# A change to a kernel

A Trainium2 kernel in raw Bass. Each change is traced through the code before it is run; then its result is given, and at the end why.

## The inputs

From the reference program:

~~~python
kernel_name = 'mk_dlrm_tower_d1_rec_r8_3e640b'
~~~

The reference program's inputs, by name, type and shape:

~~~text
dense_ctx: float32 [2048, 16]
ids: int32 [2048, 32]
tbl_0: float32 [1250, 64]
tbl_1: float32 [1250, 64]
tbl_2: float32 [1000, 64]
tbl_3: float32 [12500, 64]
tbl_4: float32 [125000, 64]
tbl_5: float32 [1250, 64]
tbl_6: float32 [1000, 64]
tbl_7: float32 [1250, 64]
tbl_8: float32 [1250, 64]
tbl_9: float32 [125000, 64]
tbl_10: float32 [1000, 64]
tbl_11: float32 [12500, 64]
tbl_12: float32 [1000, 64]
tbl_13: float32 [1000, 64]
tbl_14: float32 [125000, 64]
tbl_15: float32 [1000, 64]
tbl_16: float32 [1000, 64]
tbl_17: float32 [12500, 64]
tbl_18: float32 [1250, 64]
tbl_19: float32 [1000, 64]
tbl_20: float32 [12500, 64]
tbl_21: float32 [1000, 64]
tbl_22: float32 [1250, 64]
tbl_23: float32 [1000, 64]
tbl_24: float32 [1000, 64]
tbl_25: float32 [1000, 64]
tbl_26: float32 [1250, 64]
tbl_27: float32 [1250, 64]
tbl_28: float32 [12500, 64]
tbl_29: float32 [12500, 64]
tbl_30: float32 [1000, 64]
tbl_31: float32 [1000, 64]
W_top1: float32 [512, 512]
b_top1: float32 [512]
W_top2: float32 [512, 256]
b_top2: float32 [256]
W_top3: float32 [256, 1]
L0_rec_kernel: float32 [64, 496, 64]
~~~

## The kernel

This version passes the check below.

~~~python
from contextlib import ExitStack
import numpy as np
import concourse.bass as bass
from concourse import mybir
F32 = mybir.dt.float32
F32R = mybir.dt.float32r
I32 = mybir.dt.int32
U32 = mybir.dt.uint32
ALU = mybir.AluOpType
ACT = mybir.ActivationFunctionType
BATCH, FIELDS, DIM, DENSE = 2048, 32, 64, 16
H1, H2 = 512, 256
PAIRS = FIELDS * (FIELDS - 1) // 2
PHASES = FIELDS // 2
N = 256
SUBS = N // 128
TILES = BATCH // N
K_COLS = PAIRS * DIM
PIECE = 1024
PIECES = K_COLS // PIECE
K_LOADS = (PIECES + 1) // 2
Z_BLOCKS = (PAIRS + DENSE) // 128
H1_BLOCKS, H2_BLOCKS = H1 // 128, H2 // 128
MLP_STEPS = H1_BLOCKS + H2_BLOCKS + 1
MLP_AT = {n + 1: n for n in range(MLP_STEPS)}
STAGE_SLOTS = 8
MOVING_SLOTS = 4
T_SLOTS = 2
PROD_SLOTS = 4
SUM_LAG = 3
K_SLOTS = 5
def plan():
    k_order, at = [], {}
    for m in range(PHASES):
        at[(2 * m, 2 * m + 1)] = len(k_order) * DIM
        k_order.append((2 * m, 2 * m + 1))
        for k in ([m - 1] if m % 2 else []) + list(range(m - m % 2)):
            for c in (2 * m, 2 * m + 1):
                for r in (2 * k, 2 * k + 1):
                    at[(r, c)] = len(k_order) * DIM
                    k_order.append((r, c))
    items = []
    for m in range(PHASES):
        if m % 2:
            chunks = [(at[(2 * m - 2, c)], 2 * DIM, c) for c in (2 * m, 2 * m + 1)]
            chunks += [(at[(2 * n, 2 * n + 1)], DIM, 2 * n + 1) for n in (m - 1, m)]
            items.append({"m": m, "k": m - 1, "tail": m // 2, "chunks": chunks})
        for k in range(0, m - 1, 2):
            chunks = [(at[(2 * kk, c)], 2 * DIM, c) for kk in (k, k + 1) for c in (2 * m, 2 * m + 1)]
            items.append({"m": m, "k": k, "tail": None, "chunks": chunks})
    def pair_row(r, c):
        return r * (FIELDS - 1) - r * (r - 1) // 2 + c - r - 1
    z_rows = [None] * (PAIRS + DENSE)
    per_bank = 2 * len(items) // Z_BLOCKS
    for i, item in enumerate(items):
        bank, s = divmod(i, per_bank)
        for q, (_, columns, c) in enumerate(item["chunks"]):
            row = 128 * (2 * bank + s % 2) + 32 * q + 2 * (s // 2)
            if columns == DIM:
                z_rows[row] = pair_row(c - 1, c)
                z_rows[row + 1] = PAIRS + 2 * item["tail"] + q - 2
            else:
                k = item["k"] + (q // 2 if item["tail"] is None else 0)
                z_rows[row] = pair_row(2 * k, c)
                z_rows[row + 1] = pair_row(2 * k + 1, c)
    assert sorted(z_rows) == list(range(PAIRS + DENSE))
    return [pair_row(r, c) for r, c in k_order], items, z_rows
HALVES = (slice(0, 64), slice(64, 128))
K_ORDER, ITEM_LIST, Z_ROWS = plan()
ITEMS = len(ITEM_LIST)
Z_BANKS = Z_BLOCKS // 2
ITEMS_PER_BANK = ITEMS // Z_BANKS
FIRST_ITEM = [next(i for i, x in enumerate(ITEM_LIST) if x["m"] >= m) for m in range(PHASES)]
LAST_ITEM = [max(i for i, x in enumerate(ITEM_LIST) if m in {c // 2 for _, _, c in x["chunks"]})
             for m in range(PHASES)]
LAST_USE = [max(i for i, x in enumerate(ITEM_LIST) if k in (x["k"], x["k"] + 1))
            for k in range(PHASES)]
TAIL_ITEM = [i for i, x in enumerate(ITEM_LIST) if x["tail"] is not None]
EARLY = 4
PREPARE = {i: [] for i in range(ITEMS + 1)}
for _p in range(EARLY, PHASES):
    PREPARE[max(LAST_ITEM[_p - MOVING_SLOTS] + 1, FIRST_ITEM[_p] - 6, 2 * _p - 7)].append((0, _p))
for _p in range(EARLY - 1):
    PREPARE[FIRST_ITEM[PHASES - 1] + 2 + 2 * _p].append((1, _p))
PREPARE[ITEMS].append((1, EARLY - 1))
FIRST_EARLY = 2
PREPARE_FIRST = {i: [] for i in range(ITEMS + 1)}
for _p in range(FIRST_EARLY, PHASES):
    PREPARE_FIRST[max(LAST_ITEM[_p - MOVING_SLOTS] + 1 if _p >= MOVING_SLOTS else 0,
                      FIRST_ITEM[_p] - min(6, _p // 2))].append((0, _p))
for _i in PREPARE:
    PREPARE_FIRST[_i] += [x for x in PREPARE[_i] if x[0]]
def last_piece(i):
    return max(col + width - 1 for col, width, _ in ITEM_LIST[i]["chunks"]) // PIECE
K_LEAD = 14
K_AHEAD = 3
K_EARLY = {-2: 5, -1: 3, 0: 1, FIRST_ITEM[2]: 2, FIRST_ITEM[3]: 2, FIRST_ITEM[4]: 1,
           FIRST_ITEM[5]: 1, FIRST_ITEM[6]: 1, FIRST_ITEM[7]: 1}
K_LOWER_AT = {i: [] for i in range(-2, ITEMS)}
_place = [i for i, n in K_EARLY.items() for _ in range(n)]
for _piece in range(len(_place), PIECES):
    _first = next(i for i in range(ITEMS) if last_piece(i) >= _piece)
    _place.append(max(_place[-1], _first - K_LEAD))
K_UPPER_AT = {i: [] for i in range(-2, ITEMS)}
for _piece in range(PIECES):
    K_LOWER_AT[_place[_piece]].append(_piece)
    K_UPPER_AT[_place[max(0, _piece - K_AHEAD)]].append(_piece)
K_POOL_AT = {7 + n: [piece] for n, piece in enumerate(range(12, PIECES - 3, 2))}
K_POOL_AT[PHASES - 1] = [PIECES - 3, PIECES - 1]
POOL_PIECES = [piece for pieces in K_POOL_AT.values() for piece in pieces]
assert not any(piece % 2 for piece in POOL_PIECES)
def pool_prepares(last):
    return sum(piece <= last for piece in POOL_PIECES)
def wait_count(engine, semaphore, count):
    if isinstance(count, int) and count <= 0:
        return
    engine.wait_ge(semaphore, count)
def dlrm_tower(nc, ids, tables, kernel, w1, b1, w2, b2, w3, dense, sel_in, ident_in, y_out):
    ctx = ExitStack()
    with ctx:
        def sb(name, shape, dt=F32):
            return ctx.enter_context(nc.sbuf_tensor(name, shape, dt))
        def sem(name):
            return ctx.enter_context(nc.semaphore(name))
        def prod_slot(i):
            return prod[:, i // 2 % (PROD_SLOTS // 2), :, i % 2, :]
        k_halves = sb("k_halves", [128, K_COLS], F32R)
        stage = sb("stage", [128, STAGE_SLOTS, SUBS, 2 * DIM])
        e_t = sb("e_t", [128, PHASES, N])
        moving = sb("moving", [128, MOVING_SLOTS, 2, 2, N], F32R)
        prod = sb("prod", [128, PROD_SLOTS // 2, 4, 2, N])
        k_raw = sb("k_raw", [128, K_SLOTS - 1, PIECE])
        w1_sb = k_raw[:, 0:2, :].rearrange("p a (b n) -> p (a b) n", n=H1)
        w2_sb = k_raw[:, 2].rearrange("p (b n) -> p b n", n=H2)
        z_sb = sb("z_sb", [128, Z_BLOCKS, N])
        h1_sb = sb("h1_sb", [128, H1_BLOCKS, N])
        k_slot = [k_raw[:, s, :] for s in range(K_SLOTS - 1)] + [h1_sb[:].rearrange("p b n -> p (b n)")]
        y_sb = h1_sb[0:1, 0, :]
        h2_sb = sb("h2_sb", [128, H2_BLOCKS, N])
        w3_sb = sb("w3_sb", [128, H2_BLOCKS])
        b1_sb = sb("b1_sb", [128, H1_BLOCKS])
        b2_sb = sb("b2_sb", [128, H2_BLOCKS])
        sel = sb("sel", [128, 94])
        ident = sb("ident", [128, 128])
        idx = sb("idx", [128, 2, 32], I32)
        t_ps = ctx.enter_context(nc.psum_tensor("t_ps", [128, T_SLOTS, 4, N], F32))
        z_ps = ctx.enter_context(nc.psum_tensor("z_ps", [128, Z_BANKS, 2, N], F32))
        e_ps = ctx.enter_context(nc.psum_tensor("e_ps", [128, 512], F32))
        mlp_ps = ctx.enter_context(nc.psum_tensor("mlp_ps", [128, 512], F32))
        ident_loaded = sem("ident_loaded")
        sel_loaded = sem("sel_loaded")
        mlp_weights_loaded = sem("mlp_weights_loaded")
        k_loaded = [sem(f"k_loaded{s}") for s in range(K_SLOTS)]
        k_rounded = sem("k_rounded")
        k_prepared = sem("k_prepared")
        k_prepared_pool = sem("k_prepared_pool")
        idx_loaded = [sem(f"idx_loaded{h}") for h in range(2)]
        first_idx_loaded = sem("first_idx_loaded")
        gathered = [sem(f"gathered{s}") for s in range(STAGE_SLOTS)]
        transposed = sem("transposed")
        upper_ready = sem("upper_ready")
        lower_ready = sem("lower_ready")
        moving_ready = sem("moving_ready")
        dense_loaded = [sem(f"dense_loaded{s}") for s in range(2)]
        half_formed = sem("half_formed")
        half_multiplied = sem("half_multiplied")
        items_summed = sem("items_summed")
        z_stored = sem("z_stored")
        mlp_formed = sem("mlp_formed")
        mlp_stored = sem("mlp_stored")
        y_written = sem("y_written")
        slots_granted = sem("slots_granted")
        def all_tiles(engine, tile):
            tile(0, True, False)
            with engine.Fori(1, TILES - 1) as t:
                tile(t, False, False)
            tile(TILES - 1, False, True)
        def wait_for_k(engine, piece):
            engine.wait_ge(k_prepared, piece + 1 - pool_prepares(piece))
            wait_count(engine, k_prepared_pool, pool_prepares(piece))
        def k_lower(tensor_tensor, prepared, piece):
            here, there = HALVES[piece % 2], HALVES[1 - piece % 2]
            cols = slice(piece * PIECE, (piece + 1) * PIECE)
            tensor_tensor(k_halves[there, cols], k_slot[piece // 2 % K_SLOTS][here],
                          k_halves[here, cols], ALU.subtract).then_inc(prepared, 1)
        block = ctx.enter_context(nc.Block())
        @block.gpsimd
        def _(pool):
            half_pairs = PHASES // 2
            def load_idx(t, half):
                for s in range(STAGE_SLOTS):
                    wait_count(pool, gathered[s], (t * 2 + half - 1) * 64)
                pool.dma_start(idx[:, half, :], ids[t, half]).then_inc(idx_loaded[half], 16)
            def tile(t, first, last):
                for p in range(PHASES):
                    half = p // half_pairs
                    if p % half_pairs == 0:
                        if first and half == 0:
                            pool.wait_ge(first_idx_loaded, 16)
                        else:
                            pool.wait_ge(idx_loaded[half], (t + half) * 16)
                    wait_count(pool, transposed, t * PHASES + p - STAGE_SLOTS + 1)
                    pool.sem_inc(slots_granted, 1)
                    for field in range(2):
                        for sub in range(SUBS):
                            column = (p % half_pairs) * 4 + 2 * field + sub
                            pool.indirect_dma_start(
                                stage[:, p % STAGE_SLOTS, sub, field * DIM:(field + 1) * DIM], None,
                                tables[2 * p + field],
                                bass.IndirectOffsetOnAxis(
                                    ap=idx[:, half, column:column + 1].bitcast(U32), axis=0),
                            ).then_inc(gathered[p % STAGE_SLOTS], 16)
                    if p == half_pairs - 1:
                        load_idx(t, 1)
                    if first:
                        for piece in K_POOL_AT.get(p, []):
                            pool.wait_ge(k_rounded, piece + 1)
                            k_lower(nc.gpsimd.tensor_tensor, k_prepared_pool, piece)
                    if p == PHASES - 1 and not last:
                        load_idx(t + 1, 0)
            all_tiles(pool, tile)
        @block.sync
        def _(sp):
            def load_k(load):
                if load >= K_SLOTS:
                    wait_for_k(sp, 2 * (load - K_SLOTS) + 1)
                partitions = 128 if 2 * load + 1 < PIECES else 64
                sp.dma_start(k_slot[load % K_SLOTS][0:partitions], kernel[load, 0:partitions]
                             ).then_inc(k_loaded[load % K_SLOTS], 16)
            def after_piece(piece):
                if piece % 2 and piece // 2 + K_SLOTS < K_LOADS:
                    load_k(piece // 2 + K_SLOTS)
                if piece == PIECES - 1:
                    wait_for_k(sp, piece)
                    for to, source in ((w1_sb, w1), (w2_sb, w2), (w3_sb[:], w3), (b1_sb[:], b1),
                                       (b2_sb[:], b2)):
                        sp.dma_start(to, source).then_inc(mlp_weights_loaded, 16)
            def load_dense(t, tail):
                i = TAIL_ITEM[tail]
                wait_count(sp, items_summed, t * ITEMS + i - PROD_SLOTS + 1)
                sp.dma_start(prod_slot(i)[DIM:DIM + 1, 2:4, :], dense[t, tail]
                             ).then_inc(dense_loaded[tail % 2], 16)
            def tile(t, first, last):
                for i in range(ITEMS):
                    if first:
                        for piece in K_LOWER_AT[i]:
                            after_piece(piece)
                    if i + 1 in TAIL_ITEM:
                        load_dense(t, TAIL_ITEM.index(i + 1))
                if not last:
                    load_dense(t + 1, 0)
            sp.dma_start(ident[:], ident_in).then_inc(ident_loaded, 16)
            load_k(0)
            load_k(1)
            sp.dma_start(sel[:], sel_in).then_inc(sel_loaded, 16)
            for load in range(2, K_SLOTS):
                load_k(load)
            load_dense(0, 0)
            for piece in K_LOWER_AT[-2] + K_LOWER_AT[-1]:
                after_piece(piece)
            all_tiles(sp, tile)
        @block.tensor
        def _(pe):
            def transpose_pair(t, p):
                g = t * PHASES + p
                uses = 2 * t + p // STAGE_SLOTS + 1
                pe.wait_ge(gathered[p % STAGE_SLOTS], uses * 64)
                wait_count(pe, upper_ready, g)
                for sub in range(SUBS):
                    last = nc.tensor.transpose(e_ps[:, sub * 128:(sub + 1) * 128],
                                               stage[:, p % STAGE_SLOTS, sub, :], ident[:])
                last.then_inc(transposed, 1)
            def form(t, i, first):
                item = ITEM_LIST[i]
                if first:
                    wait_for_k(pe, last_piece(i))
                pe.wait_ge(moving_ready, t * PHASES + item["m"] + 1)
                for q, (col, width, c) in enumerate(item["chunks"]):
                    if q % 2 == 0:
                        wait_count(pe, half_multiplied, 2 * (t * ITEMS + i - T_SLOTS) + q // 2 + 1)
                    for half in range(2):
                        last = nc.tensor.matmul(
                            t_ps[0:width, i % T_SLOTS, q, :], k_halves[:, col:col + width],
                            moving[:, (c // 2) % MOVING_SLOTS, c % 2, half, :],
                            start=(half == 0), stop=(half == 1))
                    if q % 2:
                        last.then_inc(half_formed, 1)
            def sum_two(t, i):
                bank, s = divmod(i, ITEMS_PER_BANK)
                selector = slice(30 - s, 62 - s)
                start, stop = s == 0, s == ITEMS_PER_BANK - 2
                two = prod[:, i // 2 % (PROD_SLOTS // 2)]
                pe.wait_ge(half_multiplied, 2 * (t * ITEMS + i + 2))
                tails = [ITEM_LIST[i + j]["tail"] for j in range(2)]
                for tail in tails:
                    if tail is not None:
                        pe.wait_ge(dense_loaded[tail % 2],
                                   (t * (len(TAIL_ITEM) // 2) + tail // 2 + 1) * 16)
                if start:
                    wait_count(pe, z_stored, (t - 1) * Z_BANKS + bank + 1)
                for q in range(4):
                    if q < 2 or tails == [None, None]:
                        last = nc.tensor.matmul(z_ps[32 * q:32 * q + 32, bank], sel[:, selector],
                                                two[:, q], start=start, stop=stop)
                        continue
                    out = z_ps[32 * q:32 * q + 32, bank]
                    if start:
                        nc.tensor.matmul(out.rearrange("p j (a n) -> p (j a) n", n=128), sel[:, 62:94],
                                         ident[:].unsqueeze(1).to_broadcast([128, 2 * SUBS, 128]),
                                         start=True, stop=False)
                    for j, tail in enumerate(tails):
                        rows = 128 if tail is None else DIM + 1
                        last = nc.tensor.matmul(out[:, j, :], sel[0:rows, selector],
                                                two[0:rows, q, j, :], start=False,
                                                stop=stop and j == 1)
                last.then_inc(items_summed, 2)
            def mlp_step(t, n, final=False):
                if n == 0:
                    pe.wait_ge(mlp_weights_loaded, 5 * 16)
                    pe.wait_ge(z_stored, (t + 1) * Z_BANKS)
                elif final:
                    stored = n if n in (H1_BLOCKS, MLP_STEPS - 1) else n - 1
                    wait_count(pe, mlp_stored, t * MLP_STEPS + stored)
                else:
                    pe.wait_ge(mlp_stored, t * MLP_STEPS + n)
                ps = e_ps if final and n % 2 else mlp_ps
                if n < H1_BLOCKS:
                    out, source, blocks = ps[:, 0:N], z_sb, Z_BLOCKS
                    weights = w1_sb[:, :, n * 128:(n + 1) * 128]
                elif n < MLP_STEPS - 1:
                    j = n - H1_BLOCKS
                    out, source, blocks = ps[:, 0:N], h1_sb, H1_BLOCKS
                    weights = w2_sb[:, :, j * 128:(j + 1) * 128]
                else:
                    out, source, blocks = ps[0:1, 0:N], h2_sb, H2_BLOCKS
                    weights = w3_sb[:].unsqueeze(2)
                for b in range(blocks):
                    last = nc.tensor.matmul(out, weights[:, b, :], source[:, b, :], start=(b == 0),
                                            stop=(b == blocks - 1))
                last.then_inc(mlp_formed, 1)
            def tile(t, first, last):
                for i in range(ITEMS + 1):
                    for ahead, p in (PREPARE_FIRST if first else PREPARE)[i]:
                        if not (last and ahead):
                            transpose_pair(t + ahead, p)
                    if i < ITEMS:
                        form(t, i, first)
                        if i == 0 and not first:
                            sum_two(t - 1, ITEMS - 2)
                        elif i % 2 and i > 1:
                            sum_two(t, i - SUM_LAG)
                        if i in MLP_AT and not first:
                            mlp_step(t - 1, MLP_AT[i])
            pe.wait_ge(ident_loaded, 16)
            for p in range(FIRST_EARLY):
                transpose_pair(0, p)
            pe.wait_ge(sel_loaded, 16)
            all_tiles(pe, tile)
            sum_two(TILES - 1, ITEMS - 2)
            pe.wait_ge(upper_ready, TILES * PHASES)
            for n in range(MLP_STEPS):
                mlp_step(TILES - 1, n, final=True)
        @block.vector
        def _(dve):
            def prepare_k(i):
                for piece in K_LOWER_AT[i]:
                    if piece not in POOL_PIECES:
                        dve.wait_ge(k_rounded, piece + 1)
                        k_lower(nc.vector.tensor_tensor, k_prepared, piece)
            def e_lower(t, p):
                dve.wait_ge(upper_ready, t * PHASES + p + 1)
                for field, here in enumerate(HALVES):
                    done = nc.vector.tensor_tensor(
                        moving[here, p % MOVING_SLOTS, field, 1, :], e_t[here, p, :],
                        moving[here, p % MOVING_SLOTS, field, 0, :], ALU.subtract)
                done.then_inc(lower_ready, 1)
            def multiply(t, i):
                item = ITEM_LIST[i]
                k, slot, target = item["k"], i % T_SLOTS, prod_slot(i)
                wait_count(dve, items_summed, t * ITEMS + i - PROD_SLOTS + 1)
                for h in range(2):
                    dve.wait_ge(half_formed, 2 * (t * ITEMS + i) + h + 1)
                    if h == 0 or item["tail"] is None:
                        nc.vector.tensor_tensor(
                            target[:, 2 * h:2 * h + 2, :], t_ps[:, slot, 2 * h:2 * h + 2, :],
                            e_t[:, k + h:k + h + 1, :].to_broadcast([128, 2, N]), ALU.mult
                        ).then_inc(half_multiplied, 1)
                    else:
                        nc.vector.tensor_tensor(
                            target[0:DIM, 2:4, :], t_ps[0:DIM, slot, 2:4, :], e_t[0:DIM, k:k + 2, :],
                            ALU.mult).then_inc(half_multiplied, 1)
            def prepare(t, i, first, last):
                for ahead, p in (PREPARE_FIRST if first else PREPARE)[i]:
                    if not (last and ahead):
                        e_lower(t + ahead, p)
            def tile(t, first, last):
                for i in range(ITEMS):
                    if first:
                        prepare(t, i, first, last)
                        prepare_k(i)
                    multiply(t, i)
                    if not first:
                        prepare(t, i, first, last)
                prepare(t, ITEMS, first, last)
            for p in range(FIRST_EARLY):
                prepare_k(p - FIRST_EARLY)
                e_lower(0, p)
            all_tiles(dve, tile)
        @block.scalar
        def _(act):
            def k_upper(piece):
                load = piece // 2
                act.wait_ge(k_loaded[load % K_SLOTS], (load // K_SLOTS + 1) * 16)
                here = HALVES[piece % 2]
                nc.scalar.copy(k_halves[here, piece * PIECE:(piece + 1) * PIECE],
                               k_slot[load % K_SLOTS][here]).then_inc(k_rounded, 1)
            def e_upper(t, p):
                act.wait_ge(transposed, t * PHASES + p + 1)
                if not isinstance(t, int) or t > 0:
                    act.wait_ge(half_multiplied, 2 * ((t - 1) * ITEMS + LAST_USE[p] + 1))
                nc.scalar.copy(e_t[:, p, :], e_ps[:, 0:N])
                before = t if p >= MOVING_SLOTS else t - 1
                wait_count(act, half_formed, 2 * (before * ITEMS + LAST_ITEM[p - MOVING_SLOTS] + 1))
                for field, here in enumerate(HALVES):
                    done = nc.scalar.copy(moving[here, p % MOVING_SLOTS, field, 0, :],
                                          e_ps[here, 0:N])
                done.then_inc(upper_ready, 1)
            def e_across(t, p):
                act.wait_ge(lower_ready, t * PHASES + p + 1)
                for field, here in enumerate(HALVES):
                    done = nc.scalar.copy(moving[HALVES[1 - field], p % MOVING_SLOTS, field],
                                          moving[here, p % MOVING_SLOTS, field])
                done.then_inc(moving_ready, 1)
            def store_z(t, bank):
                act.wait_ge(items_summed, t * ITEMS + (bank + 1) * ITEMS_PER_BANK)
                nc.scalar.copy(z_sb[:, 2 * bank:2 * bank + 2, :], z_ps[:, bank]).then_inc(z_stored, 1)
            def mlp_step(t, n, final=False):
                act.wait_ge(mlp_formed, t * MLP_STEPS + n + 1)
                ps = e_ps if final and n % 2 else mlp_ps
                if n < H1_BLOCKS:
                    nc.scalar.activation(h1_sb[:, n, :], ps[:, 0:N], ACT.Relu,
                                         bias=b1_sb[:, n:n + 1]).then_inc(mlp_stored, 1)
                elif n < MLP_STEPS - 1:
                    j = n - H1_BLOCKS
                    nc.scalar.activation(h2_sb[:, j, :], ps[:, 0:N], ACT.Relu,
                                         bias=b2_sb[:, j:j + 1]).then_inc(mlp_stored, 1)
                else:
                    nc.scalar.copy(y_sb, ps[0:1, 0:N]).then_inc(mlp_stored, 1)
                    act.wait_ge(mlp_stored, (t + 1) * MLP_STEPS)
                    act.dma_start(y_out[t], y_sb).then_inc(y_written, 16)
            def tile(t, first, last):
                waiting = []
                for i in range(ITEMS + 1):
                    now = [(t + ahead, p) for ahead, p in (PREPARE_FIRST if first else PREPARE)[i]
                           if not (last and ahead)]
                    for which in now:
                        e_upper(*which)
                        if first and i < ITEMS:
                            e_across(*which)
                    bank, s = divmod(i - SUM_LAG + 1, ITEMS_PER_BANK)
                    if s == 0 and bank > 0:
                        store_z(t, bank - 1)
                    if i == ITEMS and not last:
                        store_z(t, Z_BANKS - 1)
                    for which in waiting:
                        e_across(*which)
                    waiting = [] if first and i < ITEMS else now
                    if first and i < ITEMS:
                        for piece in K_UPPER_AT[i]:
                            k_upper(piece)
                    if i in MLP_AT and not first:
                        mlp_step(t - 1, MLP_AT[i])
                for which in waiting:
                    e_across(*which)
                if not first:
                    act.wait_ge(y_written, t * 16)
            act.dma_start(idx[:, 0, :], ids[0, 0]).then_inc(first_idx_loaded, 16)
            for p in range(FIRST_EARLY):
                for piece in K_UPPER_AT[p - FIRST_EARLY]:
                    k_upper(piece)
                e_upper(0, p)
                e_across(0, p)
            all_tiles(act, tile)
            store_z(TILES - 1, Z_BANKS - 1)
            for n in range(MLP_STEPS):
                mlp_step(TILES - 1, n, final=True)
            act.wait_ge(y_written, TILES * 16)
def kernel(**inputs):
    import concourse.bacc as bacc
    from concourse.bass_utils import run_bass_kernel_spmd
    nc = bacc.Bacc("TRN2", target_bir_lowering=False, num_devices=1)
    arrays = {}
    def give(name, array):
        array = np.ascontiguousarray(array)
        arrays[name] = array
        return nc.dram_tensor(name, array.shape, mybir.dt.from_np(array.dtype),
                              kind="ExternalInput").ap()
    ids = np.asarray(inputs["ids"]).reshape(TILES, SUBS, 128, 2, PHASES // 2, 2)
    ids = give("ids_in", ids.transpose(0, 3, 2, 4, 5, 1).reshape(TILES, 2, 128, 32))
    tables = [give(f"table_{f}", inputs[f"tbl_{f}"]) for f in range(FIELDS)]
    k = np.asarray(inputs["L0_rec_kernel"])[:, K_ORDER, :].reshape(DIM, PIECES, PIECE)
    k = np.concatenate([k, k[:, :2 * K_LOADS - PIECES]], axis=1).transpose(1, 0, 2)
    k = give("kernel_in", k.reshape(K_LOADS, 2 * DIM, PIECE))
    w1 = give("w1_in", np.asarray(inputs["W_top1"])[Z_ROWS].reshape(Z_BLOCKS, 128, H1).transpose(1, 0, 2))
    b1 = give("b1_in", np.asarray(inputs["b_top1"]).reshape(H1_BLOCKS, 128).T)
    w2 = give("w2_in", np.asarray(inputs["W_top2"]).reshape(H1_BLOCKS, 128, H2).transpose(1, 0, 2))
    b2 = give("b2_in", np.asarray(inputs["b_top2"]).reshape(H2_BLOCKS, 128).T)
    w3 = give("w3_in", np.asarray(inputs["W_top3"]).reshape(H2_BLOCKS, 128).T)
    dense = np.asarray(inputs["dense_ctx"]).reshape(TILES, N, DENSE // 2, 2)
    dense = give("dense_in", dense.transpose(0, 2, 3, 1).reshape(TILES, DENSE // 2, 1, 2, N))
    sel = np.zeros((128, 94), np.float32)
    sel[0:64, 30] = 1.0
    sel[64:128, 31] = 1.0
    sel = give("sel_in", sel)
    ident = give("ident_in", np.eye(128, dtype=np.float32))
    y = nc.dram_tensor("y_out", (TILES, 1, N), F32, kind="ExternalOutput").ap()
    dlrm_tower(nc, ids, tables, k, w1, b1, w2, b2, w3, dense, sel, ident, y)
    result = run_bass_kernel_spmd(nc, [arrays], core_ids=[0])
    return result.results[0]["y_out"].reshape(BATCH, 1)
~~~

## The check

Each version is built for the chip and then run in the instruction-level simulator with its race detector on. The run must end, and the outputs must be finite and agree with the reference within bounds. A version can fail by a data race, a semaphore race, a deadlock, NaN or inf, wrong values, a read of memory that it has not written, or a refusal by the build. The simulator fills memory that was never written with NaN and refuses most reads of bytes that still belong to an earlier tile.

## Change 1, to the kernel above

~~~diff
--- before.py
+++ after.py
@@ -22,13 +22,13 @@
 Z_BLOCKS = (PAIRS + DENSE) // 128
 H1_BLOCKS, H2_BLOCKS = H1 // 128, H2 // 128
 MLP_STEPS = H1_BLOCKS + H2_BLOCKS + 1
-MLP_AT = {n + 1: n for n in range(MLP_STEPS)}
-STAGE_SLOTS = 8
+MLP_AT = {n + 2: n for n in range(MLP_STEPS)}
+STAGE_SLOTS = 4
 MOVING_SLOTS = 4
 T_SLOTS = 2
-PROD_SLOTS = 4
-SUM_LAG = 3
-K_SLOTS = 5
+PROD_SLOTS = 6
+SUM_LAG = 5
+K_SLOTS = 4
 def plan():
     k_order, at = [], {}
     for m in range(PHASES):
@@ -189,7 +189,7 @@
             half_pairs = PHASES // 2
             def load_idx(t, half):
                 for s in range(STAGE_SLOTS):
-                    wait_count(pool, gathered[s], (t * 2 + half - 1) * 64)
+                    wait_count(pool, gathered[s], (t * 2 + half - 1) * (half_pairs // STAGE_SLOTS) * 64)
                 pool.dma_start(idx[:, half, :], ids[t, half]).then_inc(idx_loaded[half], 16)
             def tile(t, first, last):
                 for p in range(PHASES):
@@ -263,7 +263,7 @@
         def _(pe):
             def transpose_pair(t, p):
                 g = t * PHASES + p
-                uses = 2 * t + p // STAGE_SLOTS + 1
+                uses = t * (PHASES // STAGE_SLOTS) + p // STAGE_SLOTS + 1
                 pe.wait_ge(gathered[p % STAGE_SLOTS], uses * 64)
                 wait_count(pe, upper_ready, g)
                 for sub in range(SUBS):
@@ -345,10 +345,12 @@
                             transpose_pair(t + ahead, p)
                     if i < ITEMS:
                         form(t, i, first)
-                        if i == 0 and not first:
+                        if i % 4 == 1 and i > 1:
+                            sum_two(t, i - SUM_LAG)
+                            sum_two(t, i - SUM_LAG + 2)
+                        elif i == 1 and not first:
+                            sum_two(t - 1, ITEMS - 4)
                             sum_two(t - 1, ITEMS - 2)
-                        elif i % 2 and i > 1:
-                            sum_two(t, i - SUM_LAG)
                         if i in MLP_AT and not first:
                             mlp_step(t - 1, MLP_AT[i])
             pe.wait_ge(ident_loaded, 16)
@@ -356,6 +358,7 @@
                 transpose_pair(0, p)
             pe.wait_ge(sel_loaded, 16)
             all_tiles(pe, tile)
+            sum_two(TILES - 1, ITEMS - 4)
             sum_two(TILES - 1, ITEMS - 2)
             pe.wait_ge(upper_ready, TILES * PHASES)
             for n in range(MLP_STEPS):
@@ -457,14 +460,17 @@
                         e_upper(*which)
                         if first and i < ITEMS:
                             e_across(*which)
-                    bank, s = divmod(i - SUM_LAG + 1, ITEMS_PER_BANK)
+                    bank, s = divmod(i - 2, ITEMS_PER_BANK)
                     if s == 0 and bank > 0:
                         store_z(t, bank - 1)
-                    if i == ITEMS and not last:
-                        store_z(t, Z_BANKS - 1)
                     for which in waiting:
                         e_across(*which)
                     waiting = [] if first and i < ITEMS else now
+                    if i == ITEMS and not last:
+                        for which in waiting:
+                            e_across(*which)
+                        waiting = []
+                        store_z(t, Z_BANKS - 1)
                     if first and i < ITEMS:
                         for piece in K_UPPER_AT[i]:
                             k_upper(piece)
~~~

### Trace

1. Hunks in order.
- Constants: `MLP_AT` moves to n+2. `STAGE_SLOTS` goes 8→4 (`stage`, `gathered`), `PROD_SLOTS` 4→6 (`prod`), `SUM_LAG` 3→5, `K_SLOTS` 5→4 (`k_raw`, `k_slot`, `k_loaded`).
- `load_idx`: the `gathered` threshold is scaled by `half_pairs // STAGE_SLOTS`.
- `transpose_pair`: `uses` is rewritten for the slot count.
- PE `tile`: sums come two pairs at a time at `i % 4 == 1`; the previous tile's last two pairs are summed at i = 1.
- PE end: an extra `sum_two(TILES - 1, ITEMS - 4)`.
- ACT `tile`: `store_z` timing becomes `i - 2`; pending `e_across` runs before the final `store_z`.

2. Sizes. The items per m are 1,1,2,2,3,3,4,4,5,5,6,6,7,7,8 for m = 1..15, so ITEMS = 64, Z_BANKS = 2, ITEMS_PER_BANK = 32, TILES = 8, PIECES = 31, K_LOADS = 16. Per partition `prod` grows 8192 bytes, `stage` shrinks 4096 and `k_raw` shrinks 4096: net zero. `w1_sb` takes `k_raw[:, 0:2]` and `w2_sb` takes `k_raw[:, 2]`; three raw slots remain, so both views exist. `k_slot[3]` is the `h1_sb` view of 4·256 = 1024 columns, which equals PIECE. No space or shape fault.

3. Do the gather counts match four slots? Each slot serves 4 phases per tile. `uses` for p = 13 is 4t + 3 + 1 = 4t + 4, correct. `load_idx(t, 1)` waits for (2t)·2·64 = 4t·64, all gathers of earlier tiles. `load_idx(t + 1, 0)` waits for (4t + 2)·64, the first half of tile t. A slot's next use is issued only after `wait_count(pool, transposed, t * PHASES + p - STAGE_SLOTS + 1)`, so only one use per slot is in flight and no later increments can fill an earlier count. Closed.

4. Can the K path deadlock in tile 0 with four slots? Load L waits for piece 2(L−4)+1. ACT rounds pieces 0..7 before `e_upper(0, 0)`, from loads 0..3. Loads 4 and 5 need pieces 1 and 3, which DVE lowers in `prepare_k(-2)`. Load 6 needs piece 5 and load 7 piece 7, lowered in `prepare_k(-1)`. Load 8 is needed by ACT at i = 4 (piece 16) and requires piece 9, lowered at i = 1. Load 10 is needed at i = 21 and requires piece 13 and Pool's piece 12. Pool lowers 12 after p = 7, when `transposed` ≥ 4 (phase 3, i = 1) and `k_rounded` ≥ 13 (ACT i = 1). Load 15, needed at i = 41, requires pieces 22 and 23: Pool at p = 12, DVE at i = 33. Each wait points to earlier work, so no cycle appears here.

5. Do the sums and multiplies cycle within a tile? PE at i = 4k+1 sums pairs starting at 4k−4 and 4k−2, leaving `items_summed` at 4k in tile 0. Those sums need multiplies up to 4k−1. `multiply(4k-1)` needs a count of 4k−6, already met by 4k−4. `form(4k+5)` needs `multiply(4k+3)`, which needs 4k−2, below 4k. At the end i = 61 brings 60, and `multiply(63)` needs 58. Tile 0 runs on.

6. Can the ACT change hang at the tile boundary? `store_z(t, 1)` waits for 64(t+1), reached only at i = 1 of the next PE tile. Before it, PE does `transpose_pair(t+1, 4)`, which waits for `upper_ready` through phase 3, and `form(t+1, 1)`, which waits for phase 2's `moving_ready`. ACT has done `e_upper` of phase 3 at i = 64 before storing, and the moved loop finishes `e_across`. No cycle. Bank 0's store at i = 34 waits for 32, reached at i = 33.

7. Does the six-slot `prod` ring stay consistent from one tile to the next? The slot is
`return prod[:, i // 2 % (PROD_SLOTS // 2), :, i % 2, :]`
It uses the item index inside the tile, with three pair slots. A tile has 32 pairs, and 32 mod 3 = 2. Pair 29 (items 58, 59) sits in slot 2, pair 30 (items 60, 61) in slot 0, pair 31 in slot 1. Pair 0 of the next tile goes to slot 0, directly over pair 30. With the previous two pair slots, 32 mod 2 = 0 and the ring closed.

8. What guards that overwrite? `multiply(1, 0)` executes
`wait_count(dve, items_summed, t * ITEMS + i - PROD_SLOTS + 1)`
which is 64 + 0 − 5 = 59. Increments come by 2, so the wait is met at 60: pairs through 29 summed, at PE i = 61 of tile 0. Pair 30 needs 62. The wait is one pair short, since it assumes the item six back holds the slot.

9. When is pair 30 read? At i = 1 of tile 1, after `form(t, 1, first)`, by `sum_two(t - 1, ITEMS - 4)`. Its matmuls read `two = prod[:, 0]`. `multiply(1, 0)` needs only `half_formed` ≥ 129 and 130 from `form(1, 0)`, which precedes that sum on PE. `form(1, 1)` waits for `half_multiplied` of item −1, that is tile 0's item 63, so it does not order the new write either way. The sum's own `pe.wait_ge(half_multiplied, 2 * (t * ITEMS + i + 2))` is 124, already met. The DVE write of slot 0, j = 0 and the PE read of item 60 are unordered.

10. The same hole opens earlier, in the dense DMA. At the end of tile 0 SP calls `load_dense(t + 1, 0)`, with TAIL_ITEM[0] = 0 and the wait again 59. It writes `prod_slot(0)[64:65, 2:4, :]`. Item 60 is no tail item (tails are 0, 2, 6, 12, 20, 30, 42, 56), so `multiply(0, 60)` writes all 128 partitions there, row 64 included. A count of 60 implies multiplies only through item 59. So this DMA is unordered with both `multiply(0, 60)`'s write and the later PE read of that pair. The Trainium skill's page "Trainium Architecture — The Big Picture" says engines run in parallel and synchronize only through semaphores; no semaphore covers this pair.

11. Remaining places. `store_z` for the last tile runs after the loop and waits for all 512 items, matched by the two final `sum_two` calls. MLP at i = 2..8 waits for `z_stored` and keeps equal order on PE and ACT. The MLP rewrites `h1_sb` only after `mlp_weights_loaded`, itself behind `wait_for_k(sp, 30)`. These close.

12. Weighing: tile 0 should progress without a hang, and the build has nothing new to refuse. The first fault is the `prod` slot 0 collision around the end of tile 0: the dense DMA, then `multiply(1, 0)`, against pair 30. It would also spoil values, since item 60's products are overwritten before summation, but the race detector should meet the missing order first. The forecast is a data race.

Verdict before the run: it fails with a data race (chance of passing: 3 in 100).

### Result

The version failed with a data race.

~~~text
RaceCondition: Single-core race (core 0)
WRITE(prod) without proper synchronization with prior op WRITE(prod) which is DVE instruction #179, but this WRITE is only synchronized with DVE instructions through #175. The current op is SDMA packets on HWDGE queue of SP (qSPDynamicHW) engines 0,1 (#31 on engine 0).
Prior Instruction I-5080 : DVE TensorTensor wait:S[half_formed]>=122 out=[dt.float32@prod_set+1024:[[6144, 128], [512, 2], [1, 256]]] in=[dt.float32@t_ps_set+512:[[2048, 128], [1, 512]], dt.float32@e_t_set+1792:[[4096, 128], [0, 2], [1, 256]]] op=AluOpType.mult  update:S[half_multiplied]++1
Current Instruction I-894 :  SP DMACopy wait:S[items_summed]>=59 out=[dt.float32@prod_set+394240:[[6144, 1], [512, 2], [1, 256]]] in=[dt.float32@dense_in_set+4096:[[256, 2], [1, 1], [1, 256]]] queue=qSPDynamicHW mode=Copy oob_is_err=True cce_op=AluOpType.bypass single_packet=False ant_dge_precooked=False  update:S[dense_loaded0]+=16
~~~

## Trying a fix

Step 10 found it: I-894, the dense DMA waiting `items_summed`>=59, overwrites row 64 of slot 0 while I-5080 (DVE #179, item 60, `half_formed`>=122) is unordered; sync reaches #175, item 59. Both waits need the slot's real last holder: 62, 64, 60 for pairs 0, 1, 2.

~~~diff
--- before.py
+++ after.py
@@ -125,4 +125,10 @@
         def prod_slot(i):
             return prod[:, i // 2 % (PROD_SLOTS // 2), :, i % 2, :]
+        def prod_free(t, i):
+            if i >= PROD_SLOTS:
+                return t * ITEMS + i - PROD_SLOTS + 1
+            ring = PROD_SLOTS // 2
+            held = max(n for n in range(ITEMS // 2) if n % ring == i // 2 % ring)
+            return (t - 1) * ITEMS + 2 * held + 2
         k_halves = sb("k_halves", [128, K_COLS], F32R)
         stage = sb("stage", [128, STAGE_SLOTS, SUBS, 2 * DIM])
@@ -238,5 +244,5 @@
             def load_dense(t, tail):
                 i = TAIL_ITEM[tail]
-                wait_count(sp, items_summed, t * ITEMS + i - PROD_SLOTS + 1)
+                wait_count(sp, items_summed, prod_free(t, i))
                 sp.dma_start(prod_slot(i)[DIM:DIM + 1, 2:4, :], dense[t, tail]
                              ).then_inc(dense_loaded[tail % 2], 16)
@@ -381,5 +387,5 @@
                 item = ITEM_LIST[i]
                 k, slot, target = item["k"], i % T_SLOTS, prod_slot(i)
-                wait_count(dve, items_summed, t * ITEMS + i - PROD_SLOTS + 1)
+                wait_count(dve, items_summed, prod_free(t, i))
                 for h in range(2):
                     dve.wait_ge(half_formed, 2 * (t * ITEMS + i) + h + 1)
~~~

The first six items of a later tile now wait for the pair that really holds their slot. The new risk is a deadlock: counts 62 and 64 arrive only at i = 1 of the next tile on PE. There `form` and both sums need only old multiplies and phases already prepared, so no cycle closes. Tile 0 keeps its waits, and SBUF use is unchanged. A hidden fault in a later tile remains possible but looks unlikely. Chance of passing: 90 in 100.

The patched version passed the check.

The patched version passed, which shows that the waits of 62 and 64 are enough and that the boundary does not deadlock in the simulator; it was not run on a chip. The wait of 60 is never the binding one, since DVE has already waited for 64 at item 2. The patch cures the fault without excess order. Items 0 and 1 of a later tile, and the dense load for item 0, can no longer start ahead of the first sum at i = 1. Items 2 and 3 already came after both sums, through `half_formed`; the dense load for item 2 already waited for the first sum and now waits for the second one too. The three hunks were not tested singly.

## Why change 1 failed

The deciding rule, from the Trainium skill's page "Trainium Architecture — The Big Picture", is that engines run in parallel and synchronize only through semaphores, so a wait protects a slot only if its count covers that slot's last holder.

Before the change, two pair slots divided the 32 pairs of a tile. The item `PROD_SLOTS` back was then the real holder across the boundary too: item 0 of tile 1 waited for 61, met at 62, with pair 30 summed.

A chip can be harmed: the dense row or item 60's products may be overwritten, though the resulting values were not run.

The trace in hindsight. The verdict was right. Steps 7 and 8 decided it: 32 mod 3 = 2, and a wait of 59 is met at 60 where pair 30 needs 62. Step 10 named the reported pair, including row 64 and the count that reaches only item 59.

Step 9's pair, `multiply(1, 0)` against the PE read of pair 30, is a second unordered access. The message does not report it, and the patched version orders it by the wait of 62. The dense load for item 2 had the same fault: its wait of 61 is met at 62, where pair 31 needs 64.

Step 12's statement that the overwrite comes "before summation" depends on the schedule and was not run. The failing run left the closures of steps 4 to 6 open beyond the point where it stopped; the patched version ran to the end. It changed the wait line in `multiply`, but not the counts in tile 0 that step 5 uses.

To carry over. When a ring's slot comes from an index that restarts each tile, check that the slot count divides the uses per tile; otherwise work out which use last held each slot before the restart and test whether the waits together order each new write after that use.
